# Handing the semaphore waits before the VectorE layer-norm statistics to a small scratch memset

A Trainium2 kernel in raw Bass, reviewed for correctness before it was run.

## The reference

~~~python
import numpy as np
import jax
import jax.numpy as jnp
def _softmax(x, axis=-1):
    return jax.nn.softmax(x, axis=axis)
def _gelu(x):
    return jax.nn.gelu(x, approximate=True)
def _silu(x):
    return jax.nn.silu(x)
def _sigmoid(x):
    return jax.nn.sigmoid(x)
def _layernorm(x, axis=-1, eps=1e-05):
    m = jnp.mean(x, axis=axis, keepdims=True)
    v = jnp.var(x, axis=axis, keepdims=True)
    return (x - m) / jnp.sqrt(v + eps)
def _scatter_add(tgt, idx, src, axis=0):
    return tgt.at[idx].add(src)
def _segment_sum(src, seg, n):
    return jax.ops.segment_sum(src, seg, n)
kernel_name = 'mk_flamingo_gated_d2_seqx_r8_84c07f'
def setup_inputs(seed: int=0):
    np.random.seed(seed)
    _w = jnp.asarray
    def _rec_inputs():
        import jax
        import jax.numpy as jnp
        _rk = jax.random.key(seed)
        x = 7.22e-05 + 1 * jax.random.normal(jax.random.fold_in(_rk, 1), (8, 256, 128), jnp.float32)
        _lenS = 256 - jax.random.randint(jax.random.fold_in(_rk, 7), (8,), 0, max(1, 256 // 4) + 1, jnp.int32)
        _lenS2 = 256 - jax.random.randint(jax.random.fold_in(_rk, 8), (8,), 0, max(1, 256 // 4) + 1, jnp.int32)
        _ctx_1024P = jax.random.normal(jax.random.fold_in(_rk, 11), (8, 16, 128), jnp.float32)
        _ctx_1024c = jax.random.dirichlet(jax.random.fold_in(_rk, 511), 0.3 * jnp.ones((16,), jnp.float32), (8, 256))
        _ctx_1024t = jnp.einsum('bsk,bkd->bsd', _ctx_1024c, _ctx_1024P)
        _ctx_1024t = _ctx_1024t * jax.lax.rsqrt(jnp.mean(jnp.square(_ctx_1024t)) + 1e-12) * 0.953939
        ctx_1024 = 4.13588e-05 + 0.999923 * (_ctx_1024t + 0.3 * jax.random.normal(jax.random.fold_in(_rk, 611), (8, 256, 128), jnp.float32))
        _g = jax.random.normal(jax.random.fold_in(_rk, 9001), (2, 2), jnp.float32)
        _g = jnp.sign(_g) * jnp.maximum(jnp.abs(_g), 1.0) + (_g == 0) * 1.0
        g_xattn = _g[0]
        g_ffn = _g[1]
        return (x, ctx_1024, g_xattn, g_ffn)
    x, ctx_1024, g_xattn, g_ffn = _rec_inputs()
    def _L0_xattn_setup():
        import jax, jax.numpy as jnp
        import numpy as np
        B, S, D_IN, D_OUT = (4, 256, 128, 128)
        key = jax.random.key(seed)
        ks = jax.random.split(key, 6)
        scale = 1.0 / np.sqrt(D_IN)
        return {'inputs_for_keys': jax.random.normal(ks[0], (B, S, D_IN), jnp.float32), 'inputs_for_values': jax.random.normal(ks[1], (B, S, D_IN), jnp.float32), 'inputs_for_queries': jax.random.normal(ks[2], (B, S, D_IN), jnp.float32), 'WK': jax.random.uniform(ks[3], (D_IN, D_OUT), jnp.float32, -scale, scale), 'WQ': jax.random.uniform(ks[4], (D_IN, D_OUT), jnp.float32, -scale, scale), 'WV': jax.random.uniform(ks[5], (D_IN, D_OUT), jnp.float32, -scale, scale)}
    _L0_xattn_all = _L0_xattn_setup()
    _L0_xattn_in = {k: v for k, v in _L0_xattn_all.items() if k in ('WK', 'WQ', 'WV')}
    del _L0_xattn_all
    def _L0_ffn_setup():
        import jax, jax.numpy as jnp
        import numpy as np
        QMAX = 127.0
        def _ste_round(v):
            return v + jax.lax.stop_gradient(jnp.round(v) - v)
        def _act_fake_quant(x, clip_factor):
            scale = jax.nn.sigmoid(clip_factor) * jnp.max(jnp.abs(x)) / QMAX
            return jnp.clip(_ste_round(x / scale), -QMAX - 1.0, QMAX) * scale
        def _weight_fake_quant(w):
            scale = jnp.max(jnp.abs(w), axis=1, keepdims=True) / QMAX
            return jnp.clip(_ste_round(w / scale), -QMAX - 1.0, QMAX) * scale
        key = jax.random.key(seed)
        k1, k2, k3, k4 = jax.random.split(key, 4)
        B, S, H, I = (8, 1024, 128, 352)
        return {'x': jax.random.normal(k1, (B, S, H), dtype=jnp.float32), 'clip_x': jnp.full((1,), 4.0, dtype=jnp.float32), 'clip_down': jnp.full((1,), 4.0, dtype=jnp.float32), 'w_gate': jax.random.normal(k2, (I, H), dtype=jnp.float32) * 0.02, 'w_up': jax.random.normal(k3, (I, H), dtype=jnp.float32) * 0.02, 'w_down': jax.random.normal(k4, (H, I), dtype=jnp.float32) * 0.02}
    _L0_ffn_all = _L0_ffn_setup()
    _L0_ffn_in = {k: v for k, v in _L0_ffn_all.items() if k in ('clip_x', 'clip_down', 'w_gate', 'w_up', 'w_down')}
    del _L0_ffn_all
    def _L1_xattn_setup():
        import jax, jax.numpy as jnp
        import numpy as np
        D_MODEL = 128
        N_HEADS = 16
        key = jax.random.key(seed)
        ks = jax.random.split(key, 11)
        B, L, S, D = (2, 256, 256, D_MODEL)
        s = 1.0 / np.sqrt(D)
        return {'Q': jax.random.normal(ks[0], (B, L, D), jnp.float32), 'K': jax.random.normal(ks[1], (B, S, D), jnp.float32), 'V': jax.random.normal(ks[2], (B, S, D), jnp.float32), 'Wq': jax.random.normal(ks[3], (D, D), jnp.float32) * s, 'bq': jnp.zeros((D,), jnp.float32), 'Wk': jax.random.normal(ks[4], (D, D), jnp.float32) * s, 'bk': jnp.zeros((D,), jnp.float32), 'Wv': jax.random.normal(ks[5], (D, D), jnp.float32) * s, 'bv': jnp.zeros((D,), jnp.float32), 'We': jax.random.normal(ks[6], (D, D), jnp.float32) * s, 'be': jnp.zeros((D,), jnp.float32)}
    _L1_xattn_all = _L1_xattn_setup()
    _L1_xattn_in = {k: v for k, v in _L1_xattn_all.items() if k in ('Wq', 'bq', 'Wk', 'bk', 'Wv', 'bv', 'We', 'be')}
    del _L1_xattn_all
    def _L1_ffn_setup():
        import jax, jax.numpy as jnp
        import numpy as np
        B, S, D, H, E, K = (4, 256, 128, 512, 8, 2)
        key = jax.random.key(seed)
        ks = jax.random.split(key, 8)
        scale = 0.02
        x = jax.random.normal(ks[0], (B, S, D), dtype=jnp.float32)
        gate_w = jax.random.normal(ks[1], (D, E), dtype=jnp.float32) * scale
        gate_b = jnp.zeros((E,), dtype=jnp.float32)
        w1 = jax.random.normal(ks[2], (E, D, H), dtype=jnp.float32) * scale
        b1 = jnp.zeros((E, H), dtype=jnp.float32)
        w2 = jax.random.normal(ks[3], (E, H, D), dtype=jnp.float32) * scale
        b2 = jnp.zeros((E, D), dtype=jnp.float32)
        return {'x': x, 'gate_w': gate_w, 'gate_b': gate_b, 'w1': w1, 'b1': b1, 'w2': w2, 'b2': b2}
    _L1_ffn_all = _L1_ffn_setup()
    _L1_ffn_in = {k: v for k, v in _L1_ffn_all.items() if k in ('gate_w', 'gate_b', 'w1', 'b1', 'w2', 'b2')}
    del _L1_ffn_all
    return {'x': x, 'ctx_1024': ctx_1024, 'g_xattn': g_xattn, 'g_ffn': g_ffn, 'L0_xattn_WK': _L0_xattn_in['WK'], 'L0_xattn_WQ': _L0_xattn_in['WQ'], 'L0_xattn_WV': _L0_xattn_in['WV'], 'L0_ffn_clip_x': _L0_ffn_in['clip_x'], 'L0_ffn_clip_down': _L0_ffn_in['clip_down'], 'L0_ffn_w_gate': _L0_ffn_in['w_gate'], 'L0_ffn_w_up': _L0_ffn_in['w_up'], 'L0_ffn_w_down': _L0_ffn_in['w_down'], 'L1_xattn_Wq': _L1_xattn_in['Wq'], 'L1_xattn_bq': _L1_xattn_in['bq'], 'L1_xattn_Wk': _L1_xattn_in['Wk'], 'L1_xattn_bk': _L1_xattn_in['bk'], 'L1_xattn_Wv': _L1_xattn_in['Wv'], 'L1_xattn_bv': _L1_xattn_in['bv'], 'L1_xattn_We': _L1_xattn_in['We'], 'L1_xattn_be': _L1_xattn_in['be'], 'L1_ffn_gate_w': _L1_ffn_in['gate_w'], 'L1_ffn_gate_b': _L1_ffn_in['gate_b'], 'L1_ffn_w1': _L1_ffn_in['w1'], 'L1_ffn_b1': _L1_ffn_in['b1'], 'L1_ffn_w2': _L1_ffn_in['w2'], 'L1_ffn_b2': _L1_ffn_in['b2']}
def reference(x, ctx_1024, g_xattn, g_ffn, L0_xattn_WK, L0_xattn_WQ, L0_xattn_WV, L0_ffn_clip_x, L0_ffn_clip_down, L0_ffn_w_gate, L0_ffn_w_up, L0_ffn_w_down, L1_xattn_Wq, L1_xattn_bq, L1_xattn_Wk, L1_xattn_bk, L1_xattn_Wv, L1_xattn_bv, L1_xattn_We, L1_xattn_be, L1_ffn_gate_w, L1_ffn_gate_b, L1_ffn_w1, L1_ffn_b1, L1_ffn_w2, L1_ffn_b2):
    import jax
    import jax.numpy as jnp
    def _L0_xattn_ref(inputs_for_keys, inputs_for_values, inputs_for_queries, WK, WQ, WV):
        import jax, jax.numpy as jnp
        import numpy as np
        B, S, D_IN, D_OUT = (4, 256, 128, 128)
        keys = jnp.einsum('bsd,de->bse', inputs_for_keys, WK)
        values = jnp.einsum('bsd,de->bse', inputs_for_values, WV)
        queries = jnp.einsum('bsd,de->bse', inputs_for_queries, WQ)
        d_k = keys.shape[-1]
        scores = jnp.einsum('bqe,bke->bqk', queries, keys) / jnp.sqrt(jnp.float32(d_k))
        q_idx = jnp.arange(S)[:, None]
        k_idx = jnp.arange(S)[None, :]
        scores = jnp.where(k_idx > q_idx, -jnp.inf, scores)
        att = jax.nn.softmax(scores, axis=-1)
        out = jnp.einsum('bqk,bke->bqe', att, values)
        return out
    def _L0_ffn_ref(x, clip_x, clip_down, w_gate, w_up, w_down):
        import jax, jax.numpy as jnp
        import numpy as np
        QMAX = 127.0
        def _ste_round(v):
            return v + jax.lax.stop_gradient(jnp.round(v) - v)
        def _act_fake_quant(x, clip_factor):
            scale = jax.nn.sigmoid(clip_factor) * jnp.max(jnp.abs(x)) / QMAX
            return jnp.clip(_ste_round(x / scale), -QMAX - 1.0, QMAX) * scale
        def _weight_fake_quant(w):
            scale = jnp.max(jnp.abs(w), axis=1, keepdims=True) / QMAX
            return jnp.clip(_ste_round(w / scale), -QMAX - 1.0, QMAX) * scale
        xq = _act_fake_quant(x, clip_x[0])
        gate = jnp.einsum('bsh,ih->bsi', xq, _weight_fake_quant(w_gate))
        up = jnp.einsum('bsh,ih->bsi', xq, _weight_fake_quant(w_up))
        h = _act_fake_quant(jax.nn.silu(gate) * up, clip_down[0])
        return jnp.einsum('bsi,hi->bsh', h, _weight_fake_quant(w_down))
    def _L1_xattn_ref(Q, K, V, Wq, bq, Wk, bk, Wv, bv, We, be):
        import jax, jax.numpy as jnp
        import numpy as np
        D_MODEL = 128
        N_HEADS = 16
        B, L, D = Q.shape
        S = K.shape[1]
        H = N_HEADS
        E = D // H
        q = (Q @ Wq + bq).reshape(B, L, H, E)
        k = (K @ Wk + bk).reshape(B, S, H, E)
        v = (V @ Wv + bv).reshape(B, S, H, E)
        scale = 1.0 / np.sqrt(E)
        scores = jnp.einsum('blhe,bshe->bhls', q, k)
        A = jax.nn.softmax(scale * scores, axis=-1)
        out = jnp.einsum('bhls,bshd->blhd', A, v).reshape(B, L, H * E)
        return out @ We + be
    def _L1_ffn_ref(x, gate_w, gate_b, w1, b1, w2, b2):
        import jax, jax.numpy as jnp
        import numpy as np
        B, S, D, H, E, K = (4, 256, 128, 512, 8, 2)
        b, s, d = x.shape
        xf = x.reshape(-1, d)
        T = xf.shape[0]
        gates = xf @ gate_w + gate_b
        scores, idx = jax.lax.top_k(gates, K)
        g = jax.nn.softmax(scores, axis=-1)
        Wte = jnp.zeros((T, E), dtype=xf.dtype).at[jnp.arange(T)[:, None], idx].add(g)
        def body(acc, p):
            w1e, b1e, w2e, b2e, we = p
            h = jax.nn.gelu(xf @ w1e + b1e, approximate=False)
            y = h @ w2e + b2e
            return (acc + we[:, None] * y, None)
        out, _ = jax.lax.scan(body, jnp.zeros_like(xf), (w1, b1, w2, b2, Wte.T))
        return out.reshape(b, s, d)
    x = x + jnp.tanh(g_xattn[0]) * _L0_xattn_ref(_layernorm(x, axis=-1), ctx_1024, ctx_1024, L0_xattn_WK, L0_xattn_WQ, L0_xattn_WV)
    x = x + jnp.tanh(g_ffn[0]) * _L0_ffn_ref(_layernorm(x, axis=-1), L0_ffn_clip_x, L0_ffn_clip_down, L0_ffn_w_gate, L0_ffn_w_up, L0_ffn_w_down)
    x = x + jnp.tanh(g_xattn[1]) * _L1_xattn_ref(_layernorm(x, axis=-1), ctx_1024, ctx_1024, L1_xattn_Wq, L1_xattn_bq, L1_xattn_Wk, L1_xattn_bk, L1_xattn_Wv, L1_xattn_bv, L1_xattn_We, L1_xattn_be)
    x = x + jnp.tanh(g_ffn[1]) * _L1_ffn_ref(_layernorm(x, axis=-1), L1_ffn_gate_w, L1_ffn_gate_b, L1_ffn_w1, L1_ffn_b1, L1_ffn_w2, L1_ffn_b2)
    return x
_drawn_inputs = setup_inputs
def setup_inputs(seed=0):
    import zlib
    import numpy as np
    out = dict(_drawn_inputs(seed))
    spreads = {'g_ffn': (-1.0, 0.6),
     'L1_xattn_bq': (0.0, 1.148),
     'L1_xattn_bk': (0.0, 2.0),
     'L1_xattn_bv': (0.0, 0.268),
     'L1_xattn_be': (0.0, 0.1),
     'L1_ffn_gate_b': (0.0, 0.328),
     'L1_ffn_b1': (0.0, 0.64),
     'L1_ffn_b2': (0.0, 0.371)}
    factors = {'L0_xattn_WK': 3.396,
     'L0_xattn_WQ': 3.479,
     'L0_ffn_w_gate': 6.754,
     'L0_ffn_w_up': 6.645,
     'L0_ffn_w_down': 6.543,
     'L1_ffn_w1': 4.185}
    for name, (base, spread) in spreads.items():
        noise = np.random.default_rng([zlib.crc32(name.encode()), seed]).standard_normal(out[name].shape)
        drawn = base * np.exp(spread * noise) if base else spread * noise
        out[name] = jnp.asarray(drawn.astype(out[name].dtype))
    for name, factor in factors.items():
        out[name] = (out[name] * factor).astype(out[name].dtype)
    return out
~~~

## The kernel before

This version passed the check below.

Parts that the change does not touch are left out, as marked.

~~~python
from contextlib import ExitStack
import numpy as np
import concourse.bass as bass
from concourse import mybir
F32, F32R, BF16 = mybir.dt.float32, mybir.dt.float32r, mybir.dt.bfloat16
U32 = mybir.dt.uint32
ACT = mybir.ActivationFunctionType
ALU = mybir.AluOpType
AX = mybir.AxisListType
ds = bass.ds
P = 128
BATCH, SEQ, DM = 8, 256, 128
TOK = BATCH * SEQ
TILES = TOK // P
HEADS, HD = 16, 8
FF0 = 352
CH = 3
CHW = [128, 128, FF0 - 256]
EXPERTS, HID = 8, 512
HC = HID // P
BLK = 512
NBLK = TOK // BLK
BT = BLK // P
LN1, LN2, LN3, LN4 = 0, 4, 4 + BATCH, 4 + BATCH + NBLK
EPS = 1e-5
QMAX = 127.0
MAGIC = 1.5 * 2.0 ** 23
MASKED = -1e30
SC0 = float(1.0 / np.sqrt(np.float32(DM)))
SC1 = float(1.0 / np.sqrt(HD))
QUADS, GROUPS = 4, 4
Q_HI, Q_LO = (0, 1), (2,)
K_HI, K_LO = (0, 2), (1,)
MROW = 24
class Step:
    def __init__(self, it, c, count):
        self.it, self.c, self.count = it, c, count
        self.par = c % 2
    @property
    def n(self):
        return 2 * self.it + self.c
    @property
    def half(self):
        return self.it + self.c // 2
    def __add__(self, k):
        return Step(self.it, self.c + k, self.count)
    @property
    def valid(self):
        return not isinstance(self.it, int) or 0 <= self.n < self.count
def wait(eng, sem, value):
    if not isinstance(value, int) or value > 0:
        eng.wait_ge(sem, value)
def skewed(eng, step, count):
    step(Step(0, -1, count))
    step(Step(0, 0, count))
    with eng.Fori(0, (count - 2) // 2) as it:
        for u in range(2):
            step(Step(it, 1 + u, count))
    step(Step(0, count - 1, count))
    step(Step(0, count, count))
def paired(eng, body, count):
    body(Step(0, 0, count), Step(0, 1, count))
    with eng.Fori(0, (count - 2) // 2) as it:
        body(Step(it, 2, count), Step(it, 3, count))
def flamingo(nc, t):
    ctx = ExitStack()
    with ctx:
        def sb(name, shape, dt=F32, scope=ctx):
            return scope.enter_context(nc.sbuf_tensor(name, shape, dt))
        sems = {}
        def sem(name):
            if name not in sems:
                sems[name] = ctx.enter_context(nc.semaphore(name))
            return sems[name]
        bank = [ctx.enter_context(nc.psum_tensor(f"bank{i}", [P, 512], F32)) for i in range(8)]
        x = sb("x", [P, TOK])
        ident = sb("ident", [P, P])
        ident_r = sb("ident_r", [P, P], F32R)
        ident_b = sb("ident_b", [P, P], BF16)
        wk0, wq0, wv0 = (sb(n, [P, DM]) for n in ("wk0", "wq0", "wv0"))
        wk1, wq1, wv1 = (sb(n, [P, DM]) for n in ("wk1", "wq1", "wv1"))
        bv1 = sb("bv1", [P, DM])
        rows = sb("rows", [64, P])
        cols = sb("cols", [P, 64])
        B1C, BQC, BKC = 0, 32, 33
        causal = sb("causal", [P, 384])
        g_in = sb("g_in", [P, 4])
        tg = sb("tg", [P, 4])
        clip = sb("clip", [P, 2])
        sig = sb("sig", [P, 2])
        magic = sb("magic", [P, 1])
        half_neg = sb("half_neg", [P, BT])
        eps = sb("eps_row", [P, BT])
        ones = sb("ones", [P, P])
        sel = {n: sb(f"sel_{n}", [P, GROUPS, P], F32R) for n in ("qhi", "qlo")}
        den_perm = sb("den_perm", [P, P])
        we_pad = sb("we_pad", [P, 2, DM])
        neg_max_pad = [sb(f"neg_max_pad{i}", [P, 2, GROUPS, P], F32R) for i in range(2)]
        stats = [sb(f"stats{i}", [P, BT, 6]) for i in range(2)]
        mv = [sb(f"mv_{i}", [P, BT, 2]) for i in range(2)]
        var_eps = [sb(f"var_eps{i}", [P, BT]) for i in range(2)]
        rstd = [sb(f"rstd_{i}", [P, BT]) for i in range(2)]
        mv1 = sb("mv_first", [P, TILES, 2])
        rstd1 = sb("rstd_first", [P, TILES])
        wq_in = sb("wq_in", [P, 2 * CH, DM])
        wd_in = sb("wd_in", [P, FF0])
        w_amax = sb("w_amax", [P, 8])
        w_scale = sb("w_scale", [P, 8])
        w_inv = sb("w_inv", [P, 8])
        wgu_t = sb("wgu_t", [P, 2 * CH, P], BF16)
        wd_t = sb("wd_t", [P, CH, DM], BF16)
        sd_row = sb("sd_row", [P, DM])
        sd_all = sb("sd_all", [P, DM])
        gate_w = sb("gate_w", [P, EXPERTS])
        gate_hi = sb("gate_hi", [P, EXPERTS], F32R)
        gate_lo = sb("gate_lo", [P, EXPERTS], F32R)
        gate_b = sb("gate_b", [EXPERTS, 1])
        b2 = sb("b2", [EXPERTS, DM])
        xt_hi = sb("xt_hi", [P, TOK], F32R)
        xt_lo = sb("xt_lo", [P, TOK], F32R)
        smalls = sb("smalls", [P, 32])
        mid = ExitStack()
        v_wide = sb("v_wide", [P, TILES, BLK], scope=mid)
        q_hi = sb("q_hi", [P, TOK], F32R, mid)
        q_lo = sb("q_lo", [P, TOK], F32R, mid)
        k_all = sb("k_all", [P, GROUPS, TOK], F32R, mid)
        ab = ExitStack()
        k_hi = sb("k_hi", [P, TOK], F32R, ab)
        k_lo = sb("k_lo", [P, TOK], F32R, ab)
        xn2_t = sb("xn2_t", [P, TOK], scope=ab)
        amax0 = sb("amax0", [P, BATCH + 8], scope=ab)
        a = ExitStack()
        w_tmp = sb("w_tmp", [P, 2 * CH * DM], scope=a)
        w_q8 = sb("w_q8", [P, 2 * CH, DM], BF16, a)
        wd_tmp = sb("wd_tmp", [P, FF0], scope=a)
        wd_q8 = sb("wd_q8", [P, FF0], BF16, a)
        ctx_in = [sb(f"ctx_in{i}", [P, 2, DM], scope=a) for i in range(2)]
        xn1 = [sb(f"xn1_{i}", [P, 2, DM], scope=a) for i in range(2)]
        cx_t = [sb(f"cx_t{i}", [P, 512], scope=a) for i in range(2)]
        qk0 = [sb(f"qk0_{i}", [P, 512], scope=a) for i in range(2)]
        v0 = [sb(f"v0_{i}", [P, 256], scope=a) for i in range(2)]
        scores0 = [sb(f"scores0_{i}", [P, 384], scope=a) for i in range(2)]
        probs0 = [sb(f"probs0_{i}", [P, 384], scope=a) for i in range(2)]
        probs0_t = [sb(f"probs0_t{i}", [P, 384], scope=a) for i in range(2)]
        xn2 = [sb(f"xn2_{i}", [P, 256], scope=a) for i in range(2)]
        nmax0 = [sb(f"nmax0_{i}", [P, 2], scope=a) for i in range(2)]
        rsum0 = [sb(f"rsum0_{i}", [P, 2], scope=a) for i in range(2)]
        rinv0 = [sb(f"rinv0_{i}", [P, 4], scope=a) for i in range(2)]
        a.close()
        b = ExitStack()
        h = sb("h", [P, CH, TOK], scope=b)
        xq_f = [sb(f"xq_f{i}", [P, BLK], scope=b) for i in range(2)]
        xq = sb("xq", [P, TOK], BF16, b)
        silu = xn3_t = [sb(f"silu{i}", [P, BLK], scope=b) for i in range(2)]
        hq = [sb(f"hq{i}", [P, CH, BLK], BF16, b) for i in range(2)]
        down = xn3 = [sb(f"down{i}", [P, BLK], scope=b) for i in range(2)]
        amax1 = sb("amax1", [P, 8], scope=b)
        gu_scale = sb("gu_scale", [P, 2 * CH], scope=b)
        b.close()
        ab.close()
        c = ExitStack()
        q_st = [sb(f"q_st{i}", [P, GROUPS, SEQ], F32R, c) for i in range(2)]
        k_st = [sb(f"k_st{i}", [P, GROUPS, SEQ], F32R, c) for i in range(2)]
        v_st = [sb(f"v_st{i}", [P, 2, BLK], scope=c) for i in range(2)]
        probs = [sb(f"probs{i}", [P, QUADS, 2, SEQ], scope=c) for i in range(2)]
        nmax = [sb(f"nmax{i}", [P, 2, GROUPS, QUADS], scope=c) for i in range(2)]
        av = sb("av", [P, 512], scope=c)
        dinv = sb("dinv", [P, 512], scope=c)
        on = sb("on", [P, 512], scope=c)
        xn4 = sb("xn4", [P, SEQ], scope=c)
        c.close()
        mid.close()
        d = ctx
        gates_t = sb("gates_t", [EXPERTS, TOK], scope=d)
        gates = sb("gates", [P, TILES, EXPERTS], scope=d)
        top = sb("top", [P, TILES, 8], scope=d)
        top_i = sb("top_i", [P, TILES, 8], U32, d)
        top_f = sb("top_f", [P, TILES, 2], scope=d)
        soft = sb("soft", [P, 4, TILES], scope=d)
        eidx = sb("eidx", [P, EXPERTS], scope=d)
        pick = [sb(f"pick{i}", [P, TILES, EXPERTS], scope=d) for i in range(2)]
        wte = sb("wte", [P, TILES, EXPERTS], scope=d)
        wte_t = sb("wte_t", [EXPERTS, TOK], scope=d)
        w1_in = [sb(f"w1_in{i}", [P, HID], scope=d) for i in range(2)]
        w1_hi = [sb(f"w1_hi{i}", [P, HID], F32R, d) for i in range(2)]
        w1_lo = [sb(f"w1_lo{i}", [P, HID], F32R, d) for i in range(2)]
        b1_cols = [sb(f"b1_cols{i}", [P, HC], scope=d) for i in range(2)]
        w2_in = [sb(f"w2_in{i}", [P, HC, DM], scope=d) for i in range(2)]
        w_tok = [sb(f"w_tok{i}", [P, TOK], scope=d) for i in range(2)]
        hid = [sb(f"hid{i}", [P, HC, BLK], scope=d) for i in range(2)]
        ytmp = [sb(f"ytmp{i}", [P, BLK], scope=d) for i in range(2)]
        acc = sb("acc", [P, TOK], scope=d)
        wte_dram = nc.dram_tensor("wte_scratch", (EXPERTS, TOK), F32, kind="Internal").ap()
        x_tiles = t["x"].rearrange("b (i p) d -> p (b i) d", p=P)
        ctx_tiles = t["ctx_1024"].rearrange("b (i p) d -> p (b i) d", p=P)
        out_tiles = t["out"].rearrange("b (i p) d -> p (b i) d", p=P)
        x3d = x[:, :].rearrange("p (i d) -> p i d", d=DM)
        block = ctx.enter_context(nc.Block())
        @block.sync
        def _(sp):
            def load_ctx(s):
                wait(sp, sem("cx_turned"), s.n - 1)
                sp.dma_start(ctx_in[s.par][:, :, :], ctx_tiles[:, ds(2 * s.n, 2), :])\
                  .then_inc(sem(f"ctx_landed{s.par}"), 16)
            load_ctx(Step(0, 0, BATCH))
            for i in range(4):
                sp.dma_start(x3d[:, 4 * i:4 * i + 4, :], x_tiles[:, 4 * i:4 * i + 4, :])\
                  .then_inc(sem(f"x_landed{i}"), 16)
                if i == 0:
                    for dst, src in ((wq0, "L0_xattn_WQ"), (wk0, "L0_xattn_WK"), (wv0, "L0_xattn_WV"),
                                     (wk1, "L1_xattn_Wk"), (wv1, "L1_xattn_Wv")):
                        sp.dma_start(dst[:, :], t[src]).then_inc(sem("wa_landed"), 16)
                    sp.wait_ge(sem("rows_set"), 1)
                    sp.dma_start(rows[0:32, :], t["L1_ffn_b1"].rearrange("e (c p) -> (e c) p", p=P))\
                      .then_inc(sem("rows_landed"), 16)
                    sp.dma_start(rows[BQC:BQC + 1, :], t["L1_xattn_bq"].rearrange("(o n) -> o n", o=1))\
                      .then_inc(sem("rows_landed"), 16)
                    sp.dma_start(rows[BKC:BKC + 1, :], t["L1_xattn_bk"].rearrange("(o n) -> o n", o=1))\
                      .then_inc(sem("rows_landed"), 16)
                    sp.dma_start(g_in[:, 0:2], t["g_xattn"].partition_broadcast(P)).then_inc(sem("g_landed"), 16)
                    sp.dma_start(g_in[:, 2:4], t["g_ffn"].partition_broadcast(P)).then_inc(sem("g_landed"), 16)
                    sp.dma_start(clip[:, 0:1], t["L0_ffn_clip_x"].partition_broadcast(P)).then_inc(sem("g_landed"), 16)
                    sp.dma_start(clip[:, 1:2], t["L0_ffn_clip_down"].partition_broadcast(P)).then_inc(sem("g_landed"), 16)
                    sp.dma_start(bv1[:, :], t["L1_xattn_bv"].partition_broadcast(P)).then_inc(sem("wa_landed"), 16)
            sp.wait_ge(sem("wq_in_set"), 1)
            for k, name in enumerate(("L0_ffn_w_gate", "L0_ffn_w_up")):
                sp.dma_start(wq_in[:, CH * k:CH * k + 2, :], t[name][0:256, :].rearrange("(c p) n -> p c n", p=P))\
                  .then_inc(sem("wffn_landed"), 16)
                sp.dma_start(wq_in[0:CHW[2], CH * k + 2, :], t[name][256:FF0, :]).then_inc(sem("wffn_landed"), 16)
            sp.dma_start(wd_in[:, :], t["L0_ffn_w_down"]).then_inc(sem("wffn_landed"), 16)
            load_ctx(Step(0, 1, BATCH))
            with sp.Fori(0, (BATCH - 2) // 2) as it:
                load_ctx(Step(it, 2, BATCH))
                load_ctx(Step(it, 3, BATCH))
            for dst, src in ((wq1, "L1_xattn_Wq"), (gate_w, "L1_ffn_gate_w"), (b2, "L1_ffn_b2")):
                sp.dma_start(dst[:, :], t[src]).then_inc(sem("wc_landed"), 16)
            sp.dma_start(gate_b[:, :], t["L1_ffn_gate_b"].rearrange("(n o) -> n o", o=1)).then_inc(sem("wc_landed"), 16)
            sp.wait_ge(sem("we_pad_set"), 1)
# ... lines 239 to 411 left out
                               bias=magic[:, 0:1], scale=smalls[:, 1:2]).then_inc(sem("x_scaled"), 1)
            def both_scale_x(s0, s1):
                scale_x(s0)
                scale_x(s1)
            paired(act, both_scale_x, NBLK)
            def silu_block(s):
                for ch in range(CH):
                    w = CHW[ch]
                    k = CH * s.n + ch
                    act.wait_ge(sem("gated"), k + 1)
                    wait(act, sem("h_done"), k - 1)
                    par = (CH * s.c + ch) % 2
                    act.activation(silu[par][0:w, :], bank[2 * ch][0:w, :], ACT.Silu,
                                   scale=gu_scale[0:w, ch:ch + 1]).then_inc(sem("silued"), 1)
            def both_silu(s0, s1):
                silu_block(s0)
                silu_block(s1)
            act.wait_ge(sem("gu_scaled"), 1)
            paired(act, both_silu, NBLK)
            act.wait_ge(sem("h_inv"), 1)
            def finish_ffn(s0, s1):
                for s in (s0, s1):
                    act.activation(h[:, :, ds(s.n * BLK, BLK)], h[:, :, ds(s.n * BLK, BLK)], ACT.Identity,
                                   bias=magic[:, 0:1], scale=smalls[:, 3:4]).then_inc(sem("h_scaled"), 1)
                for s in (s0, s1):
                    act.wait_ge(sem("xn3_turned"), s.n + 1)
                    wait(act, sem("q_projected"), s.n - 1)
                    act.activation(xn3_t[s.par][:, :], bank[2 + s.par][:, :], ACT.Copy).then_inc(sem("xn3_t_ready"), 1)
                for s in (s0, s1):
                    act.wait_ge(sem("q_projected"), s.n + 1)
                    act.activation(q_hi[:, ds(s.n * BLK, BLK)], bank[4 + s.par][:, :], ACT.Identity,
                                   bias=cols[:, BQC:BQC + 1]).then_inc(sem("q_hi_done"), 1)
            paired(act, finish_ffn, NBLK)
            def step_c(s):
                m, o = s + 1, s + (-1)
                def take_q(u):
                    act.wait_ge(sem("q_slotted"), 2 * m.n + u + 1)
                    if u == 0:
                        wait(act, sem("st_done"), 16 * (m.n - 1))
                    act.activation(q_st[m.par][:, 2 * u:2 * u + 2, :], bank[5 + u][:, :]
                                   .rearrange("p (g s) -> p g s", g=2), ACT.Copy).then_inc(sem("q_staged"), 1)
                def exps(quad):
                    wait(act, sem("attended"), 4 * s.n + quad - 1)
                    for j in range(QUADS):
                        act.wait_ge(sem("st_done"), 16 * s.n + 4 * quad + j + 1)
                        act.activation(probs[quad % 2][:, j, :, :], bank[2 + j % 2][:, :]
                                       .rearrange("p (r s) -> p r s", r=2), ACT.Exp, scale=SC1)\
                           .then_inc(sem("exped"), 1)
                if m.valid:
                    take_q(0)
                if s.valid:
                    exps(0)
                if m.valid:
                    take_q(1)
                if s.valid:
                    for quad in range(1, 4):
                        exps(quad)
                    act.wait_ge(sem("attended"), 4 * s.n + 4)
                    wait(act, sem("on_ready"), s.n)
                    act.activation(av[:, :], bank[4][:, :], ACT.Copy).then_inc(sem("av_ready"), 1)
                if o.valid:
                    act.wait_ge(sem("xn4_turned"), o.n + 1)
                    act.activation(xt_hi[:, ds(o.n * SEQ, SEQ)], bank[5][:, 0:256], ACT.Copy)\
                       .then_inc(sem("xt_hi_done"), 1)
            act.wait_ge(sem("k_slotted"), 16 * 3 * HEADS)
            skewed(act, step_c, BATCH)
            for k in range(NBLK):
                act.wait_ge(sem("gates_done"), k + 1)
                act.activation(gates_t[:, k * BLK:(k + 1) * BLK], bank[k][0:EXPERTS, :], ACT.Identity,
                               bias=gate_b[:, 0:1]).then_inc(sem("gates_t_ready"), 1)
            act.wait_ge(sem("top_gap"), 1)
            act.activation(soft[:, 1, :], soft[:, 0, :], ACT.Exp).then_inc(sem("top_exp"), 1)
            for k in range(NBLK):
                act.wait_ge(sem("wte_turning"), k + 1)
                act.activation(wte_t[:, k * BLK:(k + 1) * BLK], bank[4 + k][0:EXPERTS, :], ACT.Copy)\
                   .then_inc(sem("wte_turned"), 1)
            def gelus(s):
                for k in range(NBLK):
                    wait(act, sem("y_done"), NBLK * s.n + k - 1)
                    for ch in range(HC):
                        act.wait_ge(sem("hid_done"), HC * (NBLK * s.n + k) + ch + 1)
                        act.activation(hid[k % 2][:, ch, :], bank[ch][:, :], ACT.Gelu,
                                       bias=b1_cols[s.par][:, ch:ch + 1]).then_inc(sem("gelued"), 1)
            def both_gelus(s0, s1):
                gelus(s0)
                gelus(s1)
            paired(act, both_gelus, EXPERTS)
        @block.vector
        def _(dve):
            dve.memset(rows[:, :], 0.0).then_inc(sem("rows_set"), 1)
            for i in range(2):
                dve.memset(neg_max_pad[i][:, :, :, :].bitcast(F32), 0.0).then_inc(sem("v_pad"), 1)
            for n in ("qhi", "qlo"):
                dve.memset(sel[n][:, :, :].bitcast(F32), 0.0).then_inc(sem("v_pad"), 1)
            dve.wait_ge(sem("ident_set"), 1)
            dve.wait_ge(sem("v_pad"), 4)
            dve.tensor_copy(ident_b[:, :], ident[:, :]).then_inc(sem("v_const"), 1)
            dve.tensor_copy(ident_r[:, :], ident[:, :]).then_inc(sem("v_const"), 1)
            iv = ident[:, :].rearrange("p (g j e) -> p g j e", g=GROUPS, e=HD)
            for n, slots in (("qhi", Q_HI), ("qlo", Q_LO)):
                for s in slots:
                    dve.tensor_copy(sel[n][:, :, :].rearrange("p g (j s e) -> p g j s e", j=QUADS, s=4)[:, :, :, s, :],
                                    iv).then_inc(sem("v_const"), 1)
            for half in range(2):
                dve.tensor_copy(den_perm[:, :].rearrange("p (w c e) -> p w c e", c=2, e=HD)[:, :, half, :],
                                ident[:, :].rearrange("p (w c e) -> p w c e", c=2, e=HD)[:, :, 1, :])\
                   .then_inc(sem("v_const"), 1)
            for k in range(4):
                dve.wait_ge(sem(f"x_landed{k}"), 16)
                for i in range(BT):
                    ins = dve.bn_stats(stats[k % 2][:, i, :], x3d[:, BT * k + i, :])
                ins.then_inc(sem("halves_done"), 1)
                dve.wait_ge(sem("halves_done"), k + 1)
                for i in range(BT):
                    ins = dve.bn_aggr(mv1[:, BT * k + i, :], stats[k % 2][:, i, :])
                ins.then_inc(sem("var_done"), 1)
            dve.wait_ge(sem("sig_exp"), 1)
            dve.tensor_scalar(sig[:, :], sig[:, :], 1.0, QMAX, ALU.add, ALU.mult).then_inc(sem("v_sig"), 1)
            dve.wait_ge(sem("v_sig"), 1)
            dve.reciprocal(sig[:, :], sig[:, :]).then_inc(sem("v_sig"), 1)
            dve.wait_ge(sem("wffn_landed"), 80)
            dve.tensor_reduce(w_amax[:, 0:6], wq_in[:, :, :], AX.X, ALU.max, apply_absolute_value=True)\
               .then_inc(sem("v_w"), 1)
            dve.tensor_reduce(w_amax[:, 6:7], wd_in[:, :], AX.X, ALU.max, apply_absolute_value=True)\
               .then_inc(sem("v_w"), 1)
            dve.wait_ge(sem("v_w"), 2)
            dve.tensor_scalar(w_scale[:, 0:7], w_amax[:, 0:7], 1.0 / QMAX, None, ALU.mult).then_inc(sem("v_w"), 1)
            dve.wait_ge(sem("v_w"), 3)
            dve.reciprocal(w_inv[:, 0:7], w_scale[:, 0:7]).then_inc(sem("w_inv_set"), 1)
            dve.tensor_scalar(sd_row[:, :], ident[:, :], w_scale[:, 6:7], None, ALU.mult).then_inc(sem("sd_diag"), 1)
            dve.wait_ge(sem("cols_turned"), 1)
            dve.tensor_copy(cols[:, :], bank[6][:, 0:64]).then_inc(sem("cols_set"), 1)
            def norm(out, src, par, i):
                return dve.tensor_scalar(out, src, mv[par][:, i, 0:1], rstd[par][:, i:i + 1], ALU.subtract, ALU.mult)
            def halves_of(par, tiles, column0):
                dve.wait_ge(sem("x_landed3"), 16)
                for i in range(tiles):
                    ins = dve.bn_stats(stats[par][:, i, :], x[:, ds(column0 + i * P, P)])
                ins.then_inc(sem("halves_done"), 1)
            def variances_of(n, par, tiles):
                dve.wait_ge(sem("x_landed3"), 16)
                dve.wait_ge(sem("halves_done"), n)
                for i in range(tiles):
                    ins = dve.bn_aggr(mv[par][:, i, :], stats[par][:, i, :])
                ins.then_inc(sem("var_done"), 1)
            def step_a(s):
                m, o = s + 1, s + (-1)
                if m.valid:
                    dve.wait_ge(sem("rstd_done"), LN1 + 4)
                    wait(dve, sem("cx_turned"), m.n - 1)
                    mv1f = mv1[:, :, :].rearrange("p i c -> p (i c)")
                    for i in range(2):
                        ins = dve.tensor_scalar(xn1[m.par][:, i, :], x[:, ds(m.n * SEQ + i * P, P)],
                                                mv1f[:, ds(4 * m.n + 2 * i, 1)], rstd1[:, ds(2 * m.n + i, 1)],
                                                ALU.subtract, ALU.mult)
                    ins.then_inc(sem("xn1_ready"), 1)
                if s.valid:
                    dve.wait_ge(sem("causal_set"), 2)
                    dve.wait_ge(sem("scored"), s.n + 1)
                    wait(dve, sem("probs0_done"), s.n - 1)
                    dve.scalar_tensor_tensor(scores0[s.par][:, :], bank[4][:, 0:384], SC0, causal[:, :],
                                             ALU.mult, ALU.add).then_inc(sem("masked"), 1)
                if o.valid:
                    dve.wait_ge(sem("rstd_done"), o.n + (LN2 + 1))
                    wait(dve, sem("xn2_turned"), o.n)
                    for i in range(2):
                        ins = norm(xn2[o.par][:, i * P:(i + 1) * P], x[:, ds(o.n * SEQ + i * P, P)], o.par, i)
                    ins.then_inc(sem("xn2_ready"), 1)
                if s.valid:
                    dve.wait_ge(sem("masked"), s.n + 1)
                    dve.tensor_reduce(nmax0[s.par][:, 0:1], scores0[s.par][:, 0:128], AX.X, ALU.max, negate=True)
                    dve.tensor_reduce(nmax0[s.par][:, 1:2], scores0[s.par][:, 128:384], AX.X, ALU.max, negate=True)\
                       .then_inc(sem("nmax0_done"), 1)
                if o.valid:
                    dve.wait_ge(sem("xn2_ready"), o.n + 1)
                    dve.tensor_reduce(amax0[:, ds(o.n, 1)], xn2[o.par][:, :], AX.X, ALU.max,
                                      apply_absolute_value=True).then_inc(sem("amax0_part"), 1)
                if m.valid:
                    dve.wait_ge(sem("qk0_projected"), m.n + 1)
                    wait(dve, sem("scored"), m.n - 1)
                    dve.tensor_copy(qk0[m.par][:, :], bank[1][:, :]).then_inc(sem("qk0_ready"), 1)
                    dve.wait_ge(sem("v0_ready"), m.n + 1)
                    dve.wait_ge(sem("v_ones"), 2)
                    wide = v_wide[:, :, :].rearrange("p i n -> p (i n)")
                    for i in range(2):
                        for u in range(2):
                            dst = wide[:, ds((2 * m.n + i) * BLK + 256 * u, 256)]\
                                .rearrange("p (j c) -> p j c", c=64)
                            for r in range(2):
                                c0 = P * i + 64 * u + 32 * r
                                ins = dve.tensor_tensor(
                                    dst[:, :, 48 * r:48 * r + 8],
                                    bank[2][:, 256 + c0:256 + c0 + 32].rearrange("p (j e) -> p j e", e=HD),
                                    bv1[:, 64 * u + 32 * r:64 * u + 32 * r + 32].rearrange("p (j e) -> p j e", e=HD),
                                    ALU.add)
                    ins.then_inc(sem("v_widened"), 1)
                    dve.wait_ge(sem("k_hi_done"), m.n + 1)
                    dve.scalar_tensor_tensor(k_lo[:, ds(m.n * SEQ, SEQ)], bank[3][:, 0:256], cols[:, BKC:BKC + 1],
                                             k_hi[:, ds(m.n * SEQ, SEQ)].bitcast(F32), ALU.add, ALU.subtract)\
                       .then_inc(sem("k_split"), 2)
                if s.valid:
                    dve.wait_ge(sem("probs0_done"), s.n + 1)
                    dve.reciprocal(rinv0[s.par][:, 0:2], rsum0[s.par][:, :]).then_inc(sem("rinv0_done"), 1)
                    dve.wait_ge(sem("rinv0_done"), s.n + 1)
                    dve.tensor_scalar(rinv0[s.par][:, 2:4], rinv0[s.par][:, 0:2], tg[:, 0:1], None, ALU.mult)\
                       .then_inc(sem("rg0_done"), 1)
                    dve.wait_ge(sem("rg0_done"), s.n + 1)
                    dve.wait_ge(sem("attended0"), s.n + 1)
                    for i in range(2):
                        ins = dve.scalar_tensor_tensor(x[:, ds(s.n * SEQ + i * P, P)], bank[6][:, i * P:(i + 1) * P],
                                                       rinv0[s.par][:, 2 + i:3 + i], x[:, ds(s.n * SEQ + i * P, P)],
                                                       ALU.mult, ALU.add)
                    ins.then_inc(sem("x1_done"), 1)
                    dve.wait_ge(sem("x1_done"), s.n + 1)
                    halves_of(s.par, 2, s.n * SEQ)
                    variances_of(s.n + (LN2 + 1), s.par, 2)
            dve.wait_ge(sem("tg_set"), 1)
            dve.wait_ge(sem("wa_landed"), 96)
            skewed(dve, step_a, BATCH)
            dve.wait_ge(sem("wgu_turned"), 1)
            dve.tensor_copy(wgu_t[:, :, :].rearrange("p c n -> p (c n)"), bank[0][:, :].bitcast(BF16)[:, 0:2 * CH * P])\
               .then_inc(sem("ffn_w_ready"), 1)
            dve.wait_ge(sem("wd_turned"), 1)
            wd_ps = bank[1][:, :].bitcast(BF16)
            dve.tensor_copy(wd_t[:, 0:2, :].rearrange("p c n -> p (c n)"), wd_ps[:, 0:2 * P]).then_inc(sem("ffn_w_ready"), 1)
            dve.tensor_copy(wd_t[0:CHW[2], 2, :], wd_ps[0:CHW[2], 2 * P:3 * P]).then_inc(sem("ffn_w_ready"), 1)
            dve.wait_ge(sem("xn2_t_ready"), BATCH)
            dve.wait_ge(sem("amax0_part"), BATCH)
            dve.tensor_reduce(amax0[:, 8:9], amax0[:, 0:8], AX.X, ALU.max).then_inc(sem("amax0_done"), 1)
            dve.wait_ge(sem("v_sig"), 2)
            dve.wait_ge(sem("gmax0"), 1)
            dve.tensor_scalar(smalls[:, 0:1], amax0[:, 9:10], sig[:, 0:1], None, ALU.mult).then_inc(sem("v_sig"), 1)
            dve.wait_ge(sem("v_sig"), 3)
            dve.reciprocal(smalls[:, 1:2], smalls[:, 0:1]).then_inc(sem("x_inv"), 1)
            dve.tensor_scalar(gu_scale[:, :], w_scale[:, 0:6], smalls[:, 0:1], None, ALU.mult)\
               .then_inc(sem("gu_scaled"), 1)
            dve.memset(h[96:128, 2, :], 0.0).then_inc(sem("h_pad"), 1)
            def round_x(s):
                dve.wait_ge(sem("x_scaled"), s.n + 1)
                dve.tensor_scalar(xq_f[s.par][:, :], xq_f[s.par][:, :], MAGIC + QMAX, MAGIC - QMAX - 1.0,
                                  ALU.min, ALU.max).then_inc(sem("x_clipped"), 1)
            def both_round_x(s0, s1):
                round_x(s0)
                round_x(s1)
                for s in (s0, s1):
                    dve.wait_ge(sem("x_clipped"), s.n + 1)
                    dve.tensor_scalar(xq[:, ds(s.n * BLK, BLK)], xq_f[s.par][:, :], MAGIC, None, ALU.subtract)\
                       .then_inc(sem("x_rounded"), 1)
            paired(dve, both_round_x, NBLK)
            def products(s0, s1):
                for s in (s0, s1):
                    for ch in range(CH):
                        w = CHW[ch]
                        k = CH * s.n + ch
                        par = (CH * s.c + ch) % 2
                        dve.wait_ge(sem("upped"), k + 1)
                        dve.wait_ge(sem("silued"), k + 1)
                        dve.scalar_tensor_tensor(h[0:w, ch, ds(s.n * BLK, BLK)], bank[2 * ch + 1][0:w, :],
                                                 gu_scale[0:w, CH + ch:CH + ch + 1], silu[par][0:w, :],
                                                 ALU.mult, ALU.mult).then_inc(sem("h_done"), 1)
                    if s is s1:
                        dve.wait_ge(sem("h_done"), CH * s0.n + CH)
                        dve.tensor_reduce(amax1[:, ds(s0.n, 1)], h[:, :, ds(s0.n * BLK, BLK)], AX.XY, ALU.max,
                                          apply_absolute_value=True).then_inc(sem("amax1_part"), 1)
                dve.wait_ge(sem("h_done"), CH * s1.n + CH)
                dve.tensor_reduce(amax1[:, ds(s1.n, 1)], h[:, :, ds(s1.n * BLK, BLK)], AX.XY, ALU.max,
                                  apply_absolute_value=True).then_inc(sem("amax1_part"), 1)
            dve.wait_ge(sem("h_pad"), 1)
            dve.wait_ge(sem("gu_scaled"), 1)
            paired(dve, products, NBLK)
            dve.wait_ge(sem("amax1_part"), NBLK)
            dve.tensor_reduce(amax1[:, 4:5], amax1[:, 0:4], AX.X, ALU.max).then_inc(sem("amax1_done"), 1)
            dve.wait_ge(sem("gmax1"), 1)
            dve.tensor_scalar(smalls[:, 2:3], amax1[:, 5:6], sig[:, 1:2], None, ALU.mult).then_inc(sem("v_sig"), 1)
            dve.wait_ge(sem("v_sig"), 4)
            dve.reciprocal(smalls[:, 3:4], smalls[:, 2:3]).then_inc(sem("h_inv"), 1)
            dve.tensor_scalar(smalls[:, 4:5], smalls[:, 2:3], tg[:, 2:3], None, ALU.mult).then_inc(sem("v_sig"), 1)
            dve.wait_ge(sem("v_sig"), 5)
# ... lines 690 to 1155 left out
_INS = ["x", "ctx_1024", "g_xattn", "g_ffn", "L0_xattn_WK", "L0_xattn_WQ", "L0_xattn_WV", "L0_ffn_clip_x",
# ... lines 1157 to 1159 left out
def kernel(**inputs):
# ... lines 1161 to 1164 left out
    for name in _INS:
        a = np.ascontiguousarray(inputs[name])
        arrays[f"in_{name}"] = a
        t[name] = nc.dram_tensor(f"in_{name}", a.shape, mybir.dt.from_np(a.dtype), kind="ExternalInput").ap()
    t["out"] = nc.dram_tensor("out_x", (BATCH, SEQ, DM), F32, kind="ExternalOutput").ap()
# ... lines 1170 to 1173 left out
~~~

## The change

The helpers `halves_of` and `variances_of` run `bn_stats` and `bn_aggr` for the later layer norms. Until now each also issued a redundant wait on `x_landed3`, which VectorE had already passed. The new version drops that wait and puts a one-column memset of a scratch tile, `wait_taker`, ahead of the statistics. The memset takes the pending semaphore wait, and the statistics instructions follow it in VectorE's queue with no wait of their own.

~~~diff
--- before.py
+++ after.py
@@ -99,8 +99,9 @@
         stats = [sb(f"stats{i}", [P, BT, 6]) for i in range(2)]
         mv = [sb(f"mv_{i}", [P, BT, 2]) for i in range(2)]
         var_eps = [sb(f"var_eps{i}", [P, BT]) for i in range(2)]
         rstd = [sb(f"rstd_{i}", [P, BT]) for i in range(2)]
+        wait_taker = sb("wait_taker", [P, 1])
         mv1 = sb("mv_first", [P, TILES, 2])
         rstd1 = sb("rstd_first", [P, TILES])
         wq_in = sb("wq_in", [P, 2 * CH, DM])
         wd_in = sb("wd_in", [P, FF0])
@@ -543,15 +544,15 @@
             dve.tensor_copy(cols[:, :], bank[6][:, 0:64]).then_inc(sem("cols_set"), 1)
             def norm(out, src, par, i):
                 return dve.tensor_scalar(out, src, mv[par][:, i, 0:1], rstd[par][:, i:i + 1], ALU.subtract, ALU.mult)
             def halves_of(par, tiles, column0):
-                dve.wait_ge(sem("x_landed3"), 16)
+                dve.memset(wait_taker[:, :], 0.0)
                 for i in range(tiles):
                     ins = dve.bn_stats(stats[par][:, i, :], x[:, ds(column0 + i * P, P)])
                 ins.then_inc(sem("halves_done"), 1)
             def variances_of(n, par, tiles):
-                dve.wait_ge(sem("x_landed3"), 16)
                 dve.wait_ge(sem("halves_done"), n)
+                dve.memset(wait_taker[:, :], 0.0)
                 for i in range(tiles):
                     ins = dve.bn_aggr(mv[par][:, i, :], stats[par][:, i, :])
                 ins.then_inc(sem("var_done"), 1)
             def step_a(s):
~~~

## The check

The check is the build for the chip, then a run in the instruction-level simulator with its race detector on. The run must end, and the outputs must be finite and agree with the reference within bounds. The ways it can end:

A. it passes
B. a data race: two accesses to the same memory (SBUF, PSUM or DRAM) that nothing orders, a PSUM bank conflict among them
C. a semaphore race: a wait that different increments can meet, or an increment or clear that is not ordered with a wait and can change what the wait sees
D. deadlock or hang: instructions wait on each other for ever, whether the build finds the cycle, the simulator stops, or the run times out
E. NaN or inf turns up in an output or on the way
F. wrong values: finite, but they differ from the reference by more than the check allows
G. a read of memory that was never written or still holds another tile's data, or an access out of bounds
H. the build refuses the kernel: no space, an operand or instruction that the hardware rules do not allow, or a check of the builder such as low-precision accumulation
I. the chip stops the program with an error

## The review, before the run

**Removed waits.** VectorE passes `dve.wait_ge(sem(f"x_landed{k}"), 16)` for k = 0..3 before any call of the helpers. Dropping `x_landed3` later therefore loses no ordering against the input DMA. No increment moved, so no count changes.

**Real dependencies.** In `step_a`, `dve.wait_ge(sem("x1_done"), s.n + 1)` still precedes `halves_of`. The memset takes that wait and `bn_stats` follows it on the same queue. In `variances_of`, `wait_ge(sem("halves_done"), n)` now precedes the memset, and `bn_aggr` comes after both. The kernel already relies on one wait covering several following instructions.

**Counts.** The first loop brings `halves_done` to 4. Step n of `step_a` raises it to n + 5, which matches `s.n + (LN2 + 1)` with LN2 = 4. LN3 = 12 and LN4 = 16 continue the same series. No deadlock follows from this.

**Space.** The peak is the feed-forward phase. Persistent tensors take about 55.5 KB, `mid` 82 KB, `ab` 24.6 KB and `b` 47 KB. That is near 209,300 bytes against about 212,800 usable, so one more [P, 1] tile fits even when padded.

**Shapes and values.** `wait_taker` is never read, so neither its value nor an uninitialised read can matter. The memset is fp32 in SBUF and legal. A memset carrying a register-valued wait does not appear elsewhere in the visible code, which is a small build risk.

**The new hazard is `wait_taker` itself.** One unrotated buffer is written by every call, and no memset increments a semaphore. Two writes are ordered only if VectorE meanwhile executes an explicit drain or waits on a semaphore raised by, or after a wait on, a later VectorE instruction.

- Within one `step_a` trip: memset, `bn_stats` raising `halves_done`, wait on `halves_done`, memset. In-order completion makes this ordered.
- Across `step_a` trips: the second memset of trip n is followed by trip n + 1's residual update, which raises `x1_done`. VectorE waits on that before the next memset, so this is ordered.
- LN3 and LN4: these callers lie in the part left out. The feed-forward phase is written in pairs, as in `for s in (s0, s1):` in `products` and `both_round_x`. If both residual updates are issued first and `halves_of` then runs for s0 and s1, the wait before the second memset is met by an instruction issued before the first memset. Nothing then orders the two writes. Likewise, if both `halves_of` calls precede both `variances_of` calls, the second `halves_done` value was raised before the first `variances_of` memset.

It remains open whether two unfenced VectorE writes to the same bytes count as a race. The kernel fences this pattern elsewhere: `dve.wait_ge(sem("v_pad"), 4)` stands between VectorE's own memsets of `sel` and its own copies into `sel`. That wait has no purpose on VectorE other than write-after-write. The VectorE page of the Trainium skill also says that the drain between instructions is not a data-visibility fence, although its measurements concern reads after writes. The old redundant waits touched no memory and carried no such risk.

The place that deserves least trust is `dve.memset(wait_taker[:, :], 0.0)` under the paired LN3 calls. If the detector accepts same-engine write order, everything else checks out.

Chances: A 0.41, B 0.49, C 0.02, D 0.02, E 0.005, F 0.01, G 0.005, H 0.035, I 0.005.

Forecast: B.

## The result

The version failed with a data race.

~~~text
RaceCondition: Single-core race (core 0)
WRITE(wait_taker) without proper synchronization with prior op WRITE(wait_taker) which is DVE instruction #322, but this WRITE is only synchronized with DVE instructions through #321.
Prior Instruction I-1827 : DVE Memset wait:S[x2_done]>=1 out=[dt.float32@wait_taker_set:[[1, 128], [1, 1]]] mode=Const constant=0 
Current Instruction I-1833 : DVE Memset wait:S[x2_done]>=2 out=[dt.float32@wait_taker_set:[[1, 128], [1, 1]]] mode=Const constant=0 
~~~

## The repair

A later version passed the same check. Against the failing version:

~~~diff
--- before.py
+++ after.py
@@ -94,19 +94,19 @@
         ones = sb("ones", [P, P])
         sel = {n: sb(f"sel_{n}", [P, GROUPS, P], F32R) for n in ("qhi", "qlo")}
         den_perm = sb("den_perm", [P, P])
         we_pad = sb("we_pad", [P, 2, DM])
         neg_max_pad = [sb(f"neg_max_pad{i}", [P, 2, GROUPS, P], F32R) for i in range(2)]
         stats = [sb(f"stats{i}", [P, BT, 6]) for i in range(2)]
         mv = [sb(f"mv_{i}", [P, BT, 2]) for i in range(2)]
         var_eps = [sb(f"var_eps{i}", [P, BT]) for i in range(2)]
         rstd = [sb(f"rstd_{i}", [P, BT]) for i in range(2)]
-        wait_taker = sb("wait_taker", [P, 1])
+        wait_taker = sb("wait_taker", [P, 4])
         mv1 = sb("mv_first", [P, TILES, 2])
         rstd1 = sb("rstd_first", [P, TILES])
         wq_in = sb("wq_in", [P, 2 * CH, DM])
         wd_in = sb("wd_in", [P, FF0])
         w_amax = sb("w_amax", [P, 8])
         w_scale = sb("w_scale", [P, 8])
         w_inv = sb("w_inv", [P, 8])
         wgu_t = sb("wgu_t", [P, 2 * CH, P], BF16)
         wd_t = sb("wd_t", [P, CH, DM], BF16)
@@ -539,25 +539,25 @@
             dve.tensor_scalar(w_scale[:, 0:7], w_amax[:, 0:7], 1.0 / QMAX, None, ALU.mult).then_inc(sem("v_w"), 1)
             dve.wait_ge(sem("v_w"), 3)
             dve.reciprocal(w_inv[:, 0:7], w_scale[:, 0:7]).then_inc(sem("w_inv_set"), 1)
             dve.tensor_scalar(sd_row[:, :], ident[:, :], w_scale[:, 6:7], None, ALU.mult).then_inc(sem("sd_diag"), 1)
             dve.wait_ge(sem("cols_turned"), 1)
             dve.tensor_copy(cols[:, :], bank[6][:, 0:64]).then_inc(sem("cols_set"), 1)
             def norm(out, src, par, i):
                 return dve.tensor_scalar(out, src, mv[par][:, i, 0:1], rstd[par][:, i:i + 1], ALU.subtract, ALU.mult)
             def halves_of(par, tiles, column0):
-                dve.memset(wait_taker[:, :], 0.0)
+                dve.memset(wait_taker[:, par:par + 1], 0.0)
                 for i in range(tiles):
                     ins = dve.bn_stats(stats[par][:, i, :], x[:, ds(column0 + i * P, P)])
                 ins.then_inc(sem("halves_done"), 1)
             def variances_of(n, par, tiles):
                 dve.wait_ge(sem("halves_done"), n)
-                dve.memset(wait_taker[:, :], 0.0)
+                dve.memset(wait_taker[:, 2 + par:3 + par], 0.0)
                 for i in range(tiles):
                     ins = dve.bn_aggr(mv[par][:, i, :], stats[par][:, i, :])
                 ins.then_inc(sem("var_done"), 1)
             def step_a(s):
                 m, o = s + 1, s + (-1)
                 if m.valid:
                     dve.wait_ge(sem("rstd_done"), LN1 + 4)
                     wait(dve, sem("cx_turned"), m.n - 1)
                     mv1f = mv1[:, :, :].rearrange("p i c -> p (i c)")
~~~

## Which parts matter

Each of these was run through the same check:

- only the part of the repair at lines 103 to 103 (from `wait_taker = sb("wait_taker", [P, 1])`) of the failing version: failed with a data race, as before
- only the part of the repair at lines 548 to 548 (from `dve.memset(wait_taker[:, :], 0.0)`) of the failing version: was refused by the build ("IndexError: slice (Some(1), Some(2), None) for dimension 1 is out of range [0, 1] for [128, 1] /   line 631, in _: skewed(dve, step_a, BATCH) /   line 58, in skewed: step(Step(it, 1 + u, count))")
- only the part of the repair at lines 554 to 554 (from `dve.memset(wait_taker[:, :], 0.0)`) of the failing version: was refused by the build ("IndexError: slice (Some(2), Some(3), None) for dimension 1 is out of range [0, 1] for [128, 1] /   line 631, in _: skewed(dve, step_a, BATCH) /   line 55, in skewed: step(Step(0, 0, count))")
- the repair without its part at lines 103 to 103 (from `wait_taker = sb("wait_taker", [P, 1])`) of the failing version: was refused by the build ("IndexError: slice (Some(2), Some(3), None) for dimension 1 is out of range [0, 1] for [128, 1] /   line 631, in _: skewed(dve, step_a, BATCH) /   line 55, in skewed: step(Step(0, 0, count))")
- the repair without its part at lines 548 to 548 (from `dve.memset(wait_taker[:, :], 0.0)`) of the failing version: failed with a data race, as before
- the repair without its part at lines 554 to 554 (from `dve.memset(wait_taker[:, :], 0.0)`) of the failing version: failed with a data race, as before

## Why

The fault is one scratch column written by every helper call. `halves_of` and `variances_of` both execute `dve.memset(wait_taker[:, :], 0.0)`, and `wait_taker` is `[P, 1]` with no parity index. Neither memset raises a semaphore. The other outputs of the helpers, `stats[par]` and `mv[par]`, rotate with `par`, so neighbouring steps write different bytes there. The new tile is the only output that does not rotate.

The tool names two VectorE memsets of that tile. The prior one carries `wait:S[x2_done]>=1` and the current one `wait:S[x2_done]>=2`. This confirms that the pending wait attaches to the memset, as intended. The wait values fit a paired body whose two steps have n = 0 and n = 1, each waiting for n + 1. The lines that issue and raise `x2_done` are left out, so this is an inference.

The prior memset is VectorE instruction #322, and the current one is "only synchronized with DVE instructions through #321". The natural reading is this order in VectorE's queue:

1. Both residual updates of the pair are issued, and the second, ending at #321, brings `x2_done` to 2.
2. The first memset (#322) waits for `x2_done` >= 1, and the `bn_stats` of the first block follow.
3. The second memset waits for `x2_done` >= 2. That value was reached by work issued before #322, so it proves nothing about #322.

The two writes cover the same 128 by 1 fp32 elements. The detector does not accept program order on VectorE alone as ordering these two writes, so it reports a race. In `step_a`, by contrast, the waits on `halves_done` and `x1_done` are each met by a later VectorE instruction than the previous memset, and no race was reported there.

The repair widens the tile to four columns. `halves_of` writes column `par` and `variances_of` writes column `2 + par`, so the two steps of a pair and the two helpers no longer share bytes. This removes the overlap between those writes and does not hide it from the detector. Later calls of the same helper with the same parity still share a column, and no race was reported there. The data was never at stake, because every write stores 0.0 and the change adds no reader.

The runs of parts show that all three edits are needed together:

- The wider tile alone still races, because both memsets still cover the whole tile.
- Either column index without the wider tile is refused with an `IndexError`. Those refusals say nothing about the race.
- Without the edit in `halves_of`, its memsets cover all four columns and the run fails with a data race.
- Without the edit in `variances_of`, a race also remains, so those memsets collide with something too.

Dropping the `x_landed3` waits plays no part, since the repaired version also lacks them and passes.

The evidence does not settle which pair collides when only the `variances_of` edit is missing, nor whether two columns indexed by `par` and shared by both helpers would be enough (not run).

## On a chip

No harm from this race would be expected on a chip: both writes store 0.0 to the same bytes and nothing in the change reads `wait_taker`, so either order leaves the same contents. This rests on the code. No run on a chip is shown.

## The review in hindsight

The forecast was right, and so was the place: the review named `wait_taker` and the paired LN3 calls as the spot to trust least.

The step that decided it was asking, for each pair of memsets, whether the wait before the later one is met by an instruction issued after the earlier one. That closed the `step_a` trips as ordered. For pairs it gave "the wait before the second memset is met by an instruction issued before the first memset", which is what the tool's #321 and #322 express. The caller was left out, so the review had to infer the batched order from `products` and `both_round_x`.

The question it left open, whether two unfenced VectorE writes to the same bytes count as a race, is now answered by the run. The fence it cited, `dve.wait_ge(sem("v_pad"), 4)`, was good evidence, since it stands between VectorE's own writes to `sel`.

Its second suspicion, that the `variances_of` memsets also lack an order, fits the run in which only that edit was missing and a race remained.

## What to carry to other kernels

A dummy memset added to carry a wait still writes memory, so check its target like any other output. If the surrounding buffers rotate by parity, check whether the scratch target rotates too, and check what orders any two writes that still share its bytes. For two writes by one engine, find the instruction that raises the semaphore the later one waits on: if it was issued before the earlier write, that wait does not order them, and in this run the race detector did not count VectorE's queue order.
